# A change to a kernel

A Trainium2 kernel in raw Bass. Each change is traced through the code before it is run; then its result is given, and at the end why.

## The kernel

This version passes the check below. Parts that the changes do not touch are left out, as marked.

~~~python
from contextlib import ExitStack
import numpy as np
import concourse.bass as bass
from concourse import mybir
P = 128
B = 32
H, D = 16, 8
BLK = 8
GB = 4
G = B // GB
GT = GB * P
E0, HID = 8, 512
NE = E0 + 1
HB = HID // P
E1, H1 = 8, 32
SLOTS = 4
RING = 4
# ... lines 18 to 25 stand in the diff
ACT = mybir.ActivationFunctionType
F32 = mybir.dt.float32
BF16 = mybir.dt.bfloat16
U32 = mybir.dt.uint32
AX = mybir.AxisListType.X
def wait(eng, sem, value):
    if not (isinstance(value, int) and value <= 0):
        eng.wait_ge(sem, value)
# ... lines 34 to 41 left out
def has_group(i, par, ahead):
    return not isinstance(i, int) or 2 * i + par + ahead < G
def batch_steps(eng, step):
    for k in range(RING):
        step(0, k)
# ... lines 47 to 53 stand in the diff
class Kernel:
    def __init__(self, nc, ins, out):
        self.nc, self.ins, self.out = nc, ins, out
        self.ctx = ExitStack()
        self.open_sems = []
    def sb(self, name, shape, dtype=F32):
        return self.ctx.enter_context(self.nc.sbuf_tensor(name, shape, dtype))
    def sem(self, name):
        self.open_sems.append(self.nc.alloc_semaphore(name=name))
        return self.open_sems[-1]
# ... lines 64 to 67 left out
    def wait_apart(self, eng, *counts):
        counts = [(sem, value if isinstance(value, int) else eng.to_reg(value)) for sem, value in counts]
        eng.wait_ge(self.const_done, CONSTS)
        for sem, value in counts:
            wait(eng, sem, value)
    def sems(self, prefix, names):
        return {n: self.sem(f"{prefix}_{n}") for n in names.split()}
    def build(self):
        nc = self.nc
        with self.ctx:
# ... lines 78 to 80 left out
            self.big = self.sb("big", [P, 2 * SLOTS * BLK * GT // 2])
            big16 = self.big[:].bitcast(BF16).rearrange("p (w s n) -> p w s n", w=2, s=SLOTS)
            self.stack = [big16[:, w] for w in range(2)]
            self.scratch = self.sb("scratch", [P, RING * 2 * BLK * P // 2])
            sc = self.scratch[:]
            self.c_in = sc[:, 0:2 * GT].rearrange("p (r n) -> p r n", r=2)
            self.cT = sc[:, 2 * GT:4 * GT].rearrange("p (r n) -> p r n", r=2)
            self.xT = sc[:, 4 * GT:6 * GT].rearrange("p (r n) -> p r n", r=2)
            self.xn = sc[:, 6 * GT:7 * GT]
            self.hat = sc[:, 7 * GT:8 * GT]
            st = sc.bitcast(BF16).rearrange("p (r w b t) -> p r w b t", r=RING, w=2, b=BLK)
            self.q_st = [st[:, r, 0] for r in range(RING)]
            self.k_high = self.sb("k_high", [P, RING, BLK, P], BF16)
            self.k_st = [(st[:, r, 1], self.k_high[:, r]) for r in range(RING)]
            self.temp = self.sb("temp", [P, 4, GT])
            self.attn_w = self.sb("attn_w", [P, 6, P])
# ... lines 97 to 102 stand in the diff
            self.consts()
            self.attention(0)
            self.ffn0()
            self.renew_semaphores()
            self.attention(1)
            self.ffn1()
    def consts(self):
        nc = self.nc
        done = self.const_done = nc.alloc_semaphore(name="const_done")
        ii = self.sb("iota_int", [P, 8], mybir.dt.int32)
        with nc.Block() as block:
            @block.gpsimd
            def _(pool):
                nc.gpsimd.memset(self.ident[:], 0.0).then_inc(done, 1)
                pool.wait_ge(done, 1)
                nc.gpsimd.affine_select(out=self.ident[:], in_=self.ident[:], compare_op=ALU.not_equal, fill=1.0,
                                        base=0, pattern=[[-1, P]], channel_multiplier=1).then_inc(done, 1)
                nc.gpsimd.iota(ii[:], pattern=[[1, 8]], base=0, channel_multiplier=0).then_inc(done, 1)
                pool.wait_ge(done, 3)
# ... lines 122 to 127 stand in the diff
        for j in range(GB):
            last = self.nc.tensor.transpose(self.psum[:, bank, j * P:(j + 1) * P], src[:, j * P:(j + 1) * P],
                                            self.ident[:])
        return last
# ... lines 132 to 144 stand in the diff
            bn = sb("bn", [P, GB, 6])
            mv = sb("mv", [P, GB, 2])
            veps = sb("veps", [P, GB])
            rstd = sb("rstd", [P, GB])
# ... lines 149 to 155 stand in the diff
            y = sb("y", [P, P])
            yT = sb("yT", [P, P])
            w_q, w_qs, w_k, w_ks, w_v, w_o = (self.attn_w[:, n] for n in range(6))
            t1, t2, rot, rest = (self.temp[:, n] for n in range(4))
            cos4 = self.rope_t[:, 0:1].to_broadcast([P, GB, P])
            sin4 = self.rope_t[:, 1:2].to_broadcast([P, GB, P])
# ... lines 162 to 168 stand in the diff
                @block.sync
                def _(sp):
                    sp.dma_start(self.attn_w[:], self.ins[f"attn_w{l}"]).then_inc(s["w_in"], 16)
                    if rope:
                        sp.dma_start(self.rope_t[:], self.ins["rope"]).then_inc(s["w_in"], 16)
                    def stack(g, slot, first):
                        sp.wait_ge(s["high"], 2 * g + 2)
# ... lines 176 to 182 stand in the diff
                        for w, terms in enumerate((Q_TERMS, K_TERMS)):
                            for par in range(2):
                                for t, part in enumerate(terms):
                                    r0 = 64 * par + 8 * t
                                    sp.dma_start(self.stack[w][r0:r0 + 8, slot],
                                                 self.parts[w][64 * par:64 * par + 64, part, bass.ts(g, GT)],
                                                 ).then_inc(s["stacked"], 16)
                    for g in range(SLOTS):
                        stack(g, g, True)
                    with sp.Fori(SLOTS, G) as g:
# ... lines 193 to 203 stand in the diff
                        pool.wait_ge(s["veps"], g + 1)
                        nc.gpsimd.tensor_tensor(rstd[:], veps[:], self.half[:, 0:GB], ALU.pow).then_inc(s["rstd"], 1)
                    def low(n, w, g):
# ... lines 207 to 213 stand in the diff
                        if has_group(i, par, 1):
                            inverse_std(g + 1)
                        low(2 * g, 0, g)
# ... lines 217 to 245 stand in the diff
                                                    ALU.subtract).then_inc(s["split_b"], 1)
                            self.wait_apart(pool, (s["split_b"], b + 1))
                            nc.gpsimd.tensor_copy(nm_parts[:, r, :, 1], nm_rest[:]).then_inc(s["split_c"], 1)
                            pool.wait_ge(s["split_c"], b + 1)
                            nc.gpsimd.tensor_tensor(nm_parts[:, r, :, 2], nm_rest[:], nm_parts[:, r, :, 1],
                                                    ALU.subtract).then_inc(s["split"], 1)
                    batch_steps(pool, step)
                @block.scalar
                def _(act):
                    def load(g, par):
# ... lines 256 to 258 left out
                        act.dma_start(four(self.c_in[:, par]), self.ins["ctx"][:, bass.ts(g, GB)],
                                      ).then_inc(c_in[par], 16)
                    def inputs(g, par):
                        act.wait_ge(s["xn_tr"], g + 1)
                        wait(act, s["q_mm"], g - 1)
                        if rope:
                            wait(act, s["qs_mm"], g - 1)
                        nc.scalar.activation(self.xT[:, par], ps[:, XN_BANK], ACT.Copy).then_inc(s["xT"], 1)
                        act.wait_ge(s["c_tr"], g + 1)
                        wait(act, s["v_mm"], g - 1)
                        nc.scalar.activation(self.cT[:, par], ps[:, C_BANK], ACT.Copy).then_inc(s["cT"], 1)
                    def split(n, w, g):
                        src = rot if rope else ps[:, (Q_BANK, K_BANK)[w]]
                        act.wait_ge(s["rot"] if rope else s[("q_mm", "k_mm")[w]], n + 1 if rope else g + 1)
                        nc.scalar.activation(self.parts[w][:, 0, bass.ts(g, GT)], src, ACT.Copy).then_inc(s["high"], 1)
                        act.wait_ge(s["rest"], n + 1)
                        nc.scalar.activation(self.parts[w][:, 1, bass.ts(g, GT)], rest, ACT.Copy).then_inc(s["mid"], 1)
# ... lines 276 to 278 left out
                    def project(i, par):
                        g = 2 * i + par
                        if has_group(i, par, 2):
                            act.wait_ge(s["c_tr"], g + 1)
# ... lines 283 to 285 left out
                        split(2 * g, 0, g)
                        split(2 * g + 1, 1, g)
                        act.wait_ge(s["v_mm"], g + 1)
                        nc.scalar.activation(self.v[:, bass.ts(g, GB)], four(ps[:, V_BANK]), ACT.Copy,
                                             ).then_inc(s["v_out"], 1)
                    group_steps(act, project)
                    def stage(i, k):
                        act.wait_ge(s["stacked"], 16 * 24 * (i + 1))
                        slot = i % SLOTS
                        q, kk = (self.stack[w][:, slot].rearrange("p (b j t) -> p j b t", b=BLK, j=GB)[:, k]
                                 for w in range(2))
                        act.dma_start(self.q_st[k], q).then_inc(staged[k], 16)
                        for par in range(2):
                            act.dma_start(self.k_st[k][par][64 * par:64 * par + 64], kk[64 * par:64 * par + 64],
                                          ).then_inc(staged[k], 16)
                    act.wait_ge(s["v_mm"], G)
                    act.wait_ge(s["low"], 2 * G)
                    stage(0, 0)
# ... lines 304 to 316 stand in the diff
                            wait(act, s["pv"], n - 1)
                            nc.scalar.activation(pt[:, unit].rearrange("p a b t -> p (a b t)"),
# ... lines 319 to 338 stand in the diff
                    def norm(g, par, loads):
                        if l == 0:
                            dve.wait_ge(x_in[par], 16 * loads)
                        for j in range(GB):
                            last = nc.vector.bn_stats(bn[:, j], self.x[:, 4 * g + j])
                        last.then_inc(s["stats"], 1)
                        self.wait_apart(dve, (s["stats"], g + 1), (s["rstd"], g))
                        for j in range(GB):
                            last = nc.vector.bn_aggr(mv[:, j], bn[:, j])
                        last.then_inc(s["mv"], 1)
                        dve.wait_ge(s["mv"], g + 1)
                        dve.wait_ge(s["rstd"], g + 1)
                        wait(dve, s["xn_tr"], g)
                        for j in range(GB):
                            last = nc.vector.tensor_scalar(self.xn[:, j * P:(j + 1) * P], self.x[:, 4 * g + j],
                                                           mv[:, j, 0:1], rstd[:, j:j + 1], ALU.subtract, ALU.mult)
                        last.then_inc(s["xn"], 1)
                    def remainder(n, w, g):
                        mm, mms = (("q_mm", "qs_mm"), ("k_mm", "ks_mm"))[w]
                        banks = ((Q_BANK, QS_BANK), (K_BANK, KS_BANK))[w]
                        if rope:
                            dve.wait_ge(s[mm], g + 1)
                            nc.vector.tensor_tensor(four(t1), four(ps[:, banks[0]]), cos4, ALU.mult).then_inc(s["t1"], 1)
                            dve.wait_ge(s[mms], g + 1)
                            nc.vector.tensor_tensor(four(t2), four(ps[:, banks[1]]), sin4, ALU.mult).then_inc(s["t2"], 1)
# ... lines 364 to 366 left out
                            nc.vector.tensor_tensor(rot, t1, t2, ALU.add).then_inc(s["rot"], 1)
# ... lines 368 to 373 left out
                    dve.wait_ge(s["w_in"], 32 if rope else 16)
# ... lines 375 to 383 left out
                    nc.vector.memset(ps[:, PV_BANK], 0.0).then_inc(s["zeroed"], 1)
                    for r in range(RING):
                        last = nc.vector.memset(self.k_st[r][0][64:P].bitcast(F32), 0.0)
                    last.then_inc(s["zeroed"], 1)
                    def step(i, k):
# ... lines 389 to 402 stand in the diff
                            nc.vector.reciprocal(rden[:], sums[:, :, D]).then_inc(s["den"], 1)
                            dve.wait_ge(s["den"], b - 2)
                            wait(dve, s["y_tr"], b - 3)
# ... lines 406 to 417 stand in the diff
                    def transposes(g, par, loads):
                        pe.wait_ge(s["xn"], g + 1)
                        wait(pe, s["xT"], g)
                        self.transpose_in(pe, XN_BANK, self.xn).then_inc(s["xn_tr"], 1)
                        pe.wait_ge(c_in[par], 16 * loads)
                        wait(pe, s["cT"], g)
                        self.transpose_in(pe, C_BANK, self.c_in[:, par]).then_inc(s["c_tr"], 1)
                    def project_one(bank, weight, rhs, done):
                        nc.tensor.matmul(ps[:, bank], weight, rhs, start=True, stop=True).then_inc(s[done], 1)
                    pe.wait_ge(s["w_in"], 32 if rope else 16)
                    transposes(0, 0, 1)
                    def project(i, par):
                        g = 2 * i + par
                        pe.wait_ge(s["xT"], g + 1)
                        wait(pe, s["rest"], 2 * g)
                        project_one(Q_BANK, w_q, self.xT[:, par], "q_mm")
                        if rope:
                            project_one(QS_BANK, w_qs, self.xT[:, par], "qs_mm")
                        if has_group(i, par, 1):
                            transposes(g + 1, 1 - par, i + (par + 1) // 2 + 1)
                        pe.wait_ge(s["cT"], g + 1)
                        project_one(K_BANK, w_k, self.cT[:, par], "k_mm")
                        if rope:
                            project_one(KS_BANK, w_ks, self.cT[:, par], "ks_mm")
                        wait(pe, s["v_out"], g)
                        for j in range(GB):
                            last = nc.tensor.matmul(ps[:, V_BANK, j * P:(j + 1) * P], self.cT[:, par, j * P:(j + 1) * P],
                                                    w_v, start=True, stop=True)
                        last.then_inc(s["v_mm"], 1)
                    group_steps(pe, project)
                    pe.wait_ge(s["rest"], 2 * G)
                    pe.wait_ge(s["zeroed"], 2)
# ... lines 450 to 518 stand in the diff
        s = self.sems("f0", """w1_in w2_in small_in stats mv veps rstd hat sq sveps srstd xn xn_tr xT logit_mm prob
            top8 idx idxf m0 m1 mask picked total rtot comb comb_tr combT up relu down acc""")
        UP_BANK, DOWN_BANK, T_BANK, MISC_BANK = 0, 4, 6, 7
        w1 = self.big[:, 0:NE * HID].rearrange("p (e n) -> p e n", e=NE)
        w2 = self.big[:, NE * HID:2 * NE * HID].rearrange("p (e b n) -> p e b n", e=NE, b=HB)
        hid = self.big[:, 2 * NE * HID:2 * NE * HID + 2 * HB * GT].rearrange("p (r b n) -> p r b n", r=2, b=HB)
        with ExitStack() as local:
            def sb(name, shape, dtype=F32):
                return local.enter_context(nc.sbuf_tensor(f"f0_{name}", shape, dtype))
# ... lines 528 to 532 left out
            mv = sb("mv", [P, GB, 2])
            veps = sb("veps", [P, GB])
            rstd = sb("rstd", [P, GB])
# ... lines 536 to 550 left out
            hat, xn, xT = self.hat, self.xn, self.xT
# ... lines 552 to 555 left out
            with nc.Block() as block:
                @block.sync
                def _(sp):
                    for dst, name in ((b1, "f0_b1"), (b2, "f0_b2"), (rw, "f0_rw"), (nw, "f0_nw")):
                        sp.dma_start(dst[:], self.ins[name]).then_inc(s["small_in"], 16)
                    sp.dma_start(w1, self.ins["f0_w1"]).then_inc(s["w1_in"], 16)
                    sp.dma_start(w2, self.ins["f0_w2"]).then_inc(s["w2_in"], 16)
                @block.gpsimd
                def _(pool):
                    def roots(g):
                        self.wait_apart(pool, (s["mv"], g + 1))
                        nc.gpsimd.tensor_scalar(veps[:], mv[:, :, 1], EPS_LN, None, ALU.add).then_inc(s["veps"], 1)
                        pool.wait_ge(s["veps"], g + 1)
                        nc.gpsimd.tensor_tensor(rstd[:], veps[:], self.half[:, 0:GB], ALU.pow).then_inc(s["rstd"], 1)
                        self.wait_apart(pool, (s["sq"], g + 1))
                        nc.gpsimd.tensor_scalar(sveps[:], sq[:], 1.0 / P, EPS_RMS, ALU.mult, ALU.add,
                                                ).then_inc(s["sveps"], 1)
                        pool.wait_ge(s["sveps"], g + 1)
                        nc.gpsimd.tensor_tensor(srstd[:], sveps[:], self.half[:, 0:GB], ALU.pow,
# ... lines 575 to 578 left out
                def _(act):
                    def squares(g):
                        act.wait_ge(s["hat"], g + 1)
                        wait(act, s["srstd"], g)
                        for j in range(GB):
                            last = nc.scalar.activation(cols(xn, j), cols(hat, j), ACT.Square,
                                                        accum_out=sq[:, j:j + 1])
                        last.then_inc(s["sq"], 1)
                    def copy_xT(g, par):
                        act.wait_ge(s["xn_tr"], g + 1)
                        wait(act, s["up"], NE * HB * (g - 1))
                        nc.scalar.activation(xT[:, par], ps[:, T_BANK], ACT.Copy, scale=nw[:, 0:1]
                                             ).then_inc(s["xT"], 1)
# ... lines 592 to 596 left out
                    def copy_combT(g, par):
                        act.wait_ge(s["comb_tr"], g + 1)
                        wait(act, s["down"], NE * (g - 1))
                        nc.scalar.activation(combT[:, par], ps[0:NE, MISC_BANK], ACT.Copy).then_inc(s["combT"], 1)
# ... lines 601 to 626 left out
                def _(dve):
                    def norm1(g):
                        for j in range(GB):
                            last = nc.vector.bn_stats(bn[:, j], self.x[:, 4 * g + j])
                        last.then_inc(s["stats"], 1)
                        self.wait_apart(dve, (s["stats"], g + 1), (s["rstd"], g))
                        for j in range(GB):
                            last = nc.vector.bn_aggr(mv[:, j], bn[:, j])
                        last.then_inc(s["mv"], 1)
                        dve.wait_ge(s["mv"], g + 1)
                        dve.wait_ge(s["rstd"], g + 1)
                        wait(dve, s["sq"], g)
                        for j in range(GB):
                            last = nc.vector.tensor_scalar(cols(hat, j), self.x[:, 4 * g + j], mv[:, j, 0:1],
                                                           rstd[:, j:j + 1], ALU.subtract, ALU.mult)
                        last.then_inc(s["hat"], 1)
                    def norm2(g):
# ... lines 644 to 646 left out
                        wait(dve, s["xn_tr"], g)
                        for j in range(GB):
                            last = nc.vector.tensor_scalar(cols(xn, j), cols(hat, j), srstd[:, j:j + 1], None,
                                                           ALU.mult)
                        last.then_inc(s["xn"], 1)
                    def route(g, par):
# ... lines 653 to 668 left out
                        nc.vector.tensor_tensor(mask[:], m0[:], m1[:], ALU.add).then_inc(s["mask"], 1)
                        dve.wait_ge(s["mask"], g + 1)
                        nc.vector.tensor_tensor(picked[:], mask[:], prob[:], ALU.mult).then_inc(s["picked"], 1)
                        nc.vector.scalar_tensor_tensor(total[:], top8[:, :, 0], EPS_TOP, top8[:, :, 1], ALU.add,
                                                       ALU.add).then_inc(s["total"], 1)
# ... lines 674 to 680 left out
                    def accumulate(n, g, par, e):
                        dve.wait_ge(s["down"], n + 1)
                        bank = DOWN_BANK + (par + e) % 2
                        for j in range(GB):
                            if e < E0:
                                last = nc.vector.scalar_tensor_tensor(
                                    self.x[:, 4 * g + j], ps[:, bank, j * P:(j + 1) * P], comb[:, par, j, e:e + 1],
                                    self.x[:, 4 * g + j], ALU.mult, ALU.add)
                            else:
                                last = nc.vector.tensor_tensor(self.x[:, 4 * g + j], ps[:, bank, j * P:(j + 1) * P],
                                                               self.x[:, 4 * g + j], ALU.add)
# ... lines 692 to 713 left out
                def _(pe):
                    def transposes(g):
                        pe.wait_ge(s["xn"], g + 1)
                        wait(pe, s["xT"], g)
                        self.transpose_in(pe, T_BANK, xn).then_inc(s["xn_tr"], 1)
                    def logits(g, par):
                        pe.wait_ge(s["xT"], g + 1)
                        wait(pe, s["combT"], g)
                        for j in range(GB):
                            last = nc.tensor.matmul(ps[:, MISC_BANK, j * E0:(j + 1) * E0], cols(xT[:, par], j), rw[:],
# ... lines 724 to 732 left out
                    def up(n, par, e):
                        for hb in range(HB):
                            wait(pe, s["relu"], HB * (n - 1) + hb + 1)
                            nc.tensor.matmul(ps[:, UP_BANK + hb], w1[:, e, hb * P:(hb + 1) * P], xT[:, par],
# ... lines 737 to 773 left out
    def ffn1(self):
        nc, ps = self.nc, self.psum
        s = self.sems("f1", """w_in w_folded fold_mm bias expand stats mv veps rstd xt xstats xmv xveps xrstd xh
            xt_tr xh_tr xtT xhT logit_mm logit top8 idx idxf mask mask_tr maskT mask16 up gelu spread hm down out
            out_dma""")
        XT_BANK, XH_BANK, UP_BANK, SPREAD_BANK, DOWN_BANK, MISC_BANK = 0, 1, 2, 4, 6, 7
        NB1 = E1 * H1 // P
        xt, xh = self.xn, self.hat
        xtT, xhT = self.xT, self.cT
        with ExitStack() as local:
            def sb(name, shape, dtype=F32):
                return local.enter_context(nc.sbuf_tensor(f"f1_{name}", shape, dtype))
# ... lines 786 to 797 left out
            mv = sb("mv", [P, 2, GB, 2])
            veps = sb("veps", [P, 2, GB])
            rstd = sb("rstd", [P, 2, GB])
# ... lines 801 to 811 left out
            with nc.Block() as block:
                @block.sync
                def _(sp):
                    pairs = ((w1, "f1_w1"), (lns, "f1_lns"), (lnb, "f1_lnb"), (b1, "f1_b1"), (w2, "f1_w2"),
                             (b2, "f1_b2"), (wg, "f1_wg"), (expand, "f1_expand"))
                    for dst, name in pairs:
                        sp.dma_start(dst[:], self.ins[name]).then_inc(s["w_in"], 16)
                    with sp.Fori(0, G) as g:
                        sp.wait_ge(s["out"], g + 1)
                        sp.dma_start(self.out[:, bass.ts(g, GB)], self.x[:, bass.ts(g, GB)]).then_inc(s["out_dma"], 16)
                    sp.wait_ge(s["out_dma"], 16 * G)
                @block.gpsimd
                def _(pool):
                    def inverse_std(g, which, ready, add, done):
                        self.wait_apart(pool, (s[ready], g + 1))
                        nc.gpsimd.tensor_scalar(veps[:, which], mv[:, which, :, 1], EPS_LN, None, ALU.add,
                                                ).then_inc(s[add], 1)
                        pool.wait_ge(s[add], g + 1)
                        nc.gpsimd.tensor_tensor(rstd[:, which], veps[:, which], self.half[:, 0:GB], ALU.pow,
                                                ).then_inc(s[done], 1)
                    with pool.Fori(0, G) as g:
                        inverse_std(g, 0, "mv", "veps", "rstd")
                        inverse_std(g, 1, "xmv", "xveps", "xrstd")
                @block.scalar
                def _(act):
                    def inputs(g):
                        act.wait_ge(s["xt_tr"], g + 1)
                        wait(act, s["logit_mm"], g)
                        nc.scalar.activation(xtT[:, 0], ps[:, XT_BANK], ACT.Copy).then_inc(s["xtT"], 1)
                        act.wait_ge(s["xh_tr"], g + 1)
                        wait(act, s["up"], 2 * g)
                        nc.scalar.activation(xhT[:, 0], ps[:, XH_BANK], ACT.Copy).then_inc(s["xhT"], 1)
                    def gelu(g, par):
                        wait(act, s["hm"], 2 * (g - 1))
                        for blk in range(NB1):
                            act.wait_ge(s["up"], 2 * g + blk + 1)
                            nc.scalar.activation(hg[:, par, blk], ps[:, UP_BANK + blk], ACT.Gelu,
                                                 bias=b1e[:, blk:blk + 1]).then_inc(s["gelu"], 1)
                    def masks(g):
                        act.wait_ge(s["mask_tr"], g + 1)
                        wait(act, s["down"], g)
                        nc.scalar.activation(maskT[:], ps[0:E1, MISC_BANK], ACT.Copy).then_inc(s["maskT"], 1)
                        wait(act, s["spread"], g)
                        nc.scalar.activation(mask16[:], ps[0:E1, MISC_BANK], ACT.Copy).then_inc(s["mask16"], 1)
                    act.wait_ge(s["w_in"], 16 * 8)
                    nc.scalar.activation(expand16[:], expand[:], ACT.Copy).then_inc(s["expand"], 1)
# ... lines 858 to 869 left out
                def _(dve):
                    def norm(g, which, src, dst, stats, mvs, ready, read, done):
                        for j in range(GB):
                            last = nc.vector.bn_stats(bn[:, which, j], src[j])
                        last.then_inc(s[stats], 1)
                        self.wait_apart(dve, (s[stats], g + 1), (s[ready], g))
                        for j in range(GB):
                            last = nc.vector.bn_aggr(mv[:, which, j], bn[:, which, j])
# ... lines 878 to 881 left out
                        for j in range(GB):
                            last = nc.vector.tensor_scalar(cols(dst, j), src[j], mv[:, which, j, 0:1],
                                                           rstd[:, which, j:j + 1], ALU.subtract, ALU.mult)
                        last.then_inc(s[done], 1)
                    def norms(g):
                        norm(g, 0, [self.x[:, 4 * g + j] for j in range(GB)], xt, "stats", "mv", "rstd", "xt_tr", "xt")
# ... lines 888 to 907 left out
                    dve.wait_ge(s["w_in"], 16 * 8)
# ... lines 909 to 913 left out
                    nc.vector.tensor_tensor(b1e[:], ps[:, DOWN_BANK, 0:NB1], b1[:], ALU.add).then_inc(s["bias"], 1)
                    route(0)
                    norms(1)
                    def step(i, par):
# ... lines 918 to 920 left out
                        for blk in range(NB1):
                            dve.wait_ge(s["gelu"], 2 * g + blk + 1)
                            nc.vector.tensor_tensor(hm[:, blk], hg[:, par, blk], ps[:, SPREAD_BANK + blk],
# ... lines 924 to 927 left out
                        nc.vector.tensor_tensor(self.x[:, bass.ts(g, GB)],
                                                ps[:, DOWN_BANK].rearrange("p (j n) -> p j n", j=GB),
                                                self.x[:, bass.ts(g, GB)], ALU.add).then_inc(s["out"], 1)
# ... lines 931 to 934 left out
                def _(pe):
# ... lines 936 to 949 left out
                    def up(g):
                        pe.wait_ge(s["xhT"], g + 1)
                        for blk in range(NB1):
                            wait(pe, s["gelu"], 2 * (g - 1) + blk + 1)
                            nc.tensor.matmul(ps[:, UP_BANK + blk],
                                             w1s[:, 4 * blk:4 * blk + 4].rearrange("p e h -> p (e h)"), xhT[:, 0],
                                             start=True, stop=True).then_inc(s["up"], 1)
                    pe.wait_ge(s["w_in"], 16 * 8)
# ... lines 958 to 968 left out
                    def step(i, par):
# ... lines 970 to 979 left out
                        for blk in range(NB1):
                            last = nc.tensor.matmul(ps[:, SPREAD_BANK + blk], expand16[:, blk * P:(blk + 1) * P],
# ... lines 982 to 988 left out
                        for j in range(GB):
                            out = ps[:, DOWN_BANK, j * P:(j + 1) * P]
                            nc.tensor.matmul(out, cols(maskT, j), b2[:], start=True, stop=False)
                            for blk in range(NB1):
                                last = nc.tensor.matmul(out, cols(hm[:, blk], j), w2[:, blk], start=False,
                                                        stop=(blk == NB1 - 1))
# ... lines 995 to 998 left out
def rope_tables():
    freqs = (np.float32(1.0) / np.float32(10000.0) ** (np.arange(0, P, 2, dtype=np.float32) / np.float32(P)))
# ... lines 1001 to 1022 left out
        return np.concatenate([a[experts], a[shared][None]], axis=0)
# ... lines 1024 to 1046 left out
~~~

## The check

Each version is built for the chip and then run in the instruction-level simulator with its race detector on. The run must end, and the outputs must be finite and agree with the reference within bounds. A version can fail by a data race, a semaphore race, a deadlock, NaN or inf, wrong values, a read of memory that it has not written, or a refusal by the build. The simulator fills memory that was never written with NaN and refuses most reads of bytes that still belong to an earlier tile.

## Change 1, to the kernel above

~~~diff
--- before.py
+++ after.py
@@ -18,8 +18,8 @@
 Q_TERMS = (0, 0, 0, 1, 1, 2)
 K_TERMS = (0, 1, 2, 0, 1, 0)
 TERM_ROWS = 8 * len(Q_TERMS)
-SCORE_ROWS = TERM_ROWS + 3
-CONSTS = 7
+MAX_ROWS = 2 * 3 * BLK
+CONSTS = 11
 SCALE = float(1.0 / np.sqrt(np.float32(D)))
 EPS_LN, EPS_RMS, EPS_TOP = 1e-5, 1e-8, 1e-6
 ALU = mybir.AluOpType
@@ -47,7 +47,7 @@
     with eng.Fori(1, B // RING - 1) as i:
         for k in range(RING):
             step(i, k)
-    for k in range(RING + 3):
+    for k in range(RING + 4):
         step(B // RING - 1 + k // RING, k % RING)
 def has_batch(i, k, off):
     return not isinstance(i, int) or 0 <= RING * i + k + off < B
@@ -97,6 +97,7 @@
             self.rope_t = self.sb("rope_t", [P, 2, P])
             self.ident = self.sb("ident", [P, P])
             self.ident16 = self.sb("ident16", [P, P], BF16)
+            self.select = self.sb("select", [MAX_ROWS, 2, BLK, P], BF16)
             self.half = self.sb("half", [P, 8])
             self.iota8 = self.sb("iota8", [P, 8])
             self.psum = self.ctx.enter_context(nc.psum_tensor("psum", [P, 8, 512], F32))
@@ -122,6 +123,12 @@
                 nc.gpsimd.tensor_copy(self.ident16[:], self.ident[:]).then_inc(done, 1)
                 nc.gpsimd.tensor_copy(self.iota8[:], ii[:]).then_inc(done, 1)
                 nc.gpsimd.memset(self.half[:], -0.5).then_inc(done, 1)
+                nc.gpsimd.memset(self.select[:], 0.0).then_inc(done, 1)
+                for part in range(3):
+                    pool.wait_ge(done, 7 + part)
+                    nc.gpsimd.affine_select(out=self.select[:], in_=self.select[:], compare_op=ALU.not_equal,
+                                            fill=1.0, base=-BLK * part, pattern=[[-3 * BLK, 2], [-1, BLK], [0, P]],
+                                            channel_multiplier=1).then_inc(done, 1)
                 nc.gpsimd.memset(self.k_high[0:64].rearrange("p r b t -> p (r b t)").bitcast(F32), 0.0,
                                  ).then_inc(done, 1)
     def transpose_in(self, pe, bank, src, **kw):
@@ -132,13 +139,12 @@
     def attention(self, l):
         nc, ps = self.nc, self.psum
         rope = l == 0
-        s = self.sems(f"a{l}", """w_in ones_set stats mv veps rstd xn xn_tr c_tr xT cT q_mm qs_mm k_mm ks_mm v_mm
+        s = self.sems(f"a{l}", """w_in cleared stats mv veps rstd xn xn_tr c_tr xT cT q_mm qs_mm k_mm ks_mm v_mm
             t1 t2 rot high rest mid low v_out stacked zeroed p1 negmax split_a split_b split_c split nm_tr nm_out
             p2 exps v_st pv u_out u_tr den y y_tr yT o_mm x_add""")
         x_in = [self.sem(f"a{l}_x_in{r}") for r in range(2)]
         c_in = [self.sem(f"a{l}_c_in{r}") for r in range(2)]
         staged = [self.sem(f"a{l}_staged{r}") for r in range(RING)]
-        nm_rows = [self.sem(f"a{l}_nm_rows{r}") for r in range(2)]
         with ExitStack() as local:
             def sb(name, shape, dtype=F32):
                 return local.enter_context(nc.sbuf_tensor(f"a{l}_{name}", shape, dtype))
@@ -149,7 +155,7 @@
             negmax = sb("negmax", [P, 2, 2, BLK])
             nm_rest = sb("nm_rest", [P, 2, BLK])
             nm_parts = sb("nm_parts", [P, 2, 2, 3, BLK], BF16)
-            nm_T = sb("nm_T", [TERM_ROWS, 2, P], BF16)
+            nm_T = sb("nm_T", [MAX_ROWS, 2, P], BF16)
             v_st = sb("v_st", [P, 2, H, D + 1])
             u = sb("u", [P, 4, P])
             rden = sb("rden", [P, H])
@@ -162,7 +168,7 @@
             pt = self.temp[:].rearrange("p (r a) n -> p r (a n)", r=2).rearrange("p r (a b t) -> p r a b t", a=2, b=4)
             XN_BANK, C_BANK, Q_BANK, QS_BANK, K_BANK, KS_BANK, V_BANK = range(7)
             P1_BANK, P2_BANK, PV_BANK, TAIL_BANK = 0, 2, 6, 7
-            tail16 = ps[:, TAIL_BANK].bitcast(BF16)
+            nm_psum = ps[0:MAX_ROWS, TAIL_BANK].bitcast(BF16)[:, 4 * P:5 * P]
             def four(ap):
                 return ap.rearrange("p (b t) -> p b t", b=GB)
             with nc.Block() as block:
@@ -176,7 +182,7 @@
                         sp.wait_ge(s["mid"], 2 * g + 2)
                         sp.wait_ge(s["low"], 2 * g + 2)
                         if first:
-                            sp.wait_ge(s["ones_set"], g + 1)
+                            sp.wait_ge(s["cleared"], g + 1)
                         else:
                             self.wait_apart(sp, *((staged[r], 48 * (g - SLOTS + 1)) for r in range(RING)))
                         wait(sp, s["stacked"], 16 * 24 * g)
@@ -193,11 +199,10 @@
                         stack(g, g - SLOTS, False)
                 @block.gpsimd
                 def _(pool):
-                    def ones(g):
-                        two_ones = float(np.array([0x3F803F80], np.uint32).view(np.float32)[0])
-                        for w, value in enumerate((0.0, two_ones)):
-                            last = nc.gpsimd.memset(self.stack[w][:, g].bitcast(F32), value)
-                        last.then_inc(s["ones_set"], 1)
+                    def clear(g):
+                        for w in range(2):
+                            last = nc.gpsimd.memset(self.stack[w][:, g].bitcast(F32), 0.0)
+                        last.then_inc(s["cleared"], 1)
                     def inverse_std(g):
                         self.wait_apart(pool, (s["mv"], g + 1))
                         nc.gpsimd.tensor_scalar(veps[:], mv[:, :, 1], EPS_LN, None, ALU.add).then_inc(s["veps"], 1)
@@ -207,7 +212,7 @@
                         pool.wait_ge(s["mid"], n + 1)
                         nc.gpsimd.tensor_tensor(self.parts[w][:, 2, bass.ts(g, GT)], rest,
                                                 self.parts[w][:, 1, bass.ts(g, GT)], ALU.subtract).then_inc(s["low"], 1)
-                    ones(0)
+                    clear(0)
                     inverse_std(0)
                     def project(i, par):
                         g = 2 * i + par
@@ -217,29 +222,21 @@
                         low(2 * g + 1, 1, g)
                     group_steps(pool, project)
                     for g in range(1, SLOTS):
-                        ones(g)
+                        clear(g)
                     for r in range(2):
                         last = nc.gpsimd.memset(v_st[:, r, :, D:D + 1], 1.0)
                     last.then_inc(s["v_st"], 1)
                     pool.wait_ge(s["v_out"], G)
                     def step(i, k):
                         b = 4 * i + k
-                        p1, p2 = has_batch(i, k, 0), has_batch(i, k, -2)
                         if has_batch(i, k, -1):
-                            r = (k - 1) % 2
-                            self.wait_apart(pool, (s["nm_out"], b))
-                            for par in range(2):
-                                pool.dma_start(self.q_st[(k - 1) % RING][64 * par + TERM_ROWS:64 * par + SCORE_ROWS]
-                                               .rearrange("p b t -> p (b t)"),
-                                               nm_T[24 * par:24 * par + 24, r]).then_inc(nm_rows[r], 16)
-                        if p2:
-                            self.wait_apart(pool, (s["pv"], 2 * (b - 3)))
-                            nc.gpsimd.tensor_copy(v_st[:, k % 2, :, 0:D],
-                                                  self.v[:, b - 2].rearrange("p (h d) -> p h d", h=H),
+                            self.wait_apart(pool, (s["pv"], 2 * (b - 2)))
+                            nc.gpsimd.tensor_copy(v_st[:, (k - 1) % 2, :, 0:D],
+                                                  self.v[:, b - 1].rearrange("p (h d) -> p h d", h=H),
                                                   ).then_inc(s["v_st"], 1)
-                        if p1:
+                        if has_batch(i, k, 0):
                             r = k % 2
-                            self.wait_apart(pool, (s["negmax"], 2 * b + 2), (s["nm_tr"], b - 1))
+                            self.wait_apart(pool, (s["negmax"], 4 * b + 4), (s["nm_tr"], b - 1))
                             nc.gpsimd.tensor_copy(nm_parts[:, r, :, 0], negmax[:, r]).then_inc(s["split_a"], 1)
                             pool.wait_ge(s["split_a"], b + 1)
                             nc.gpsimd.tensor_tensor(nm_rest[:], negmax[:, r], nm_parts[:, r, :, 0],
@@ -304,13 +301,6 @@
                     stage(0, 1)
                     def step(i, k):
                         b = 4 * i + k
-                        p1, p2 = has_batch(i, k, 0), has_batch(i, k, -2)
-                        if has_batch(i, k, -1):
-                            r = (k - 1) % 2
-                            act.wait_ge(s["nm_tr"], b)
-                            if has_batch(i, k, -3):
-                                act.wait_ge(nm_rows[r], 32 * (2 * i + (k - 3) // 2 + 1))
-                            nc.scalar.activation(nm_T[:, r], tail16[0:TERM_ROWS, 0:P], ACT.Copy).then_inc(s["nm_out"], 1)
                         def exp(unit):
                             n = 2 * (b - 2) + unit
                             act.wait_ge(s["p2"], n + 1)
@@ -319,20 +309,23 @@
                                                  ps[:, P2_BANK + 2 * unit:P2_BANK + 2 * unit + 2]
                                                  .rearrange("p a n -> p (a n)"),
                                                  ACT.Exp, scale=SCALE).then_inc(s["exps"], 1)
-                        if p2:
+                        if has_batch(i, k, -3):
+                            act.wait_ge(s["pv"], 2 * (b - 3) + 2)
+                            wait(act, s["u_tr"], b - 3)
+                            nc.scalar.activation(u[:], four(ps[:, PV_BANK]), ACT.Copy).then_inc(s["u_out"], 1)
+                        if has_batch(i, k, -2):
                             exp(0)
+                            exp(1)
+                        if has_batch(i, k, 2):
+                            stage(i + (k + 2) // 4, (k + 2) % 4)
+                        if has_batch(i, k, -1):
+                            act.wait_ge(s["nm_tr"], b)
+                            wait(act, s["p2"], 2 * (b - 3) + 2)
+                            nc.scalar.activation(nm_T[:, (k - 1) % 2], nm_psum, ACT.Copy).then_inc(s["nm_out"], 1)
                         if has_batch(i, k, -3):
                             act.wait_ge(s["y_tr"], b - 2)
                             wait(act, s["o_mm"], b - 3)
                             nc.scalar.activation(yT[:], ps[:, TAIL_BANK, 0:P], ACT.Copy).then_inc(s["yT"], 1)
-                        if p2:
-                            exp(1)
-                        if has_batch(i, k, 2):
-                            stage(i + (k + 2) // 4, (k + 2) % 4)
-                        if p2:
-                            act.wait_ge(s["pv"], 2 * (b - 2) + 2)
-                            wait(act, s["u_tr"], b - 2)
-                            nc.scalar.activation(u[:], four(ps[:, PV_BANK]), ACT.Copy).then_inc(s["u_out"], 1)
                     batch_steps(act, step)
                 @block.vector
                 def _(dve):
@@ -389,14 +382,23 @@
                         b = 4 * i + k
                         r = k % 2
                         def maxima(unit):
-                            dve.wait_ge(s["p1"], 2 * b + unit + 1)
+                            half, par = unit // 2, unit % 2
+                            dve.wait_ge(s["p1"], 4 * b + unit + 1)
                             if unit == 0:
                                 wait(dve, s["split"], b - 1)
-                            nc.vector.tensor_reduce(negmax[:, r, :, 4 * unit:4 * unit + 4],
-                                                    ps[:, P1_BANK:P1_BANK + 2].rearrange("p a (b t) -> p a b t", b=4),
+                            nc.vector.tensor_reduce(negmax[:, r, par, 4 * half:4 * half + 4],
+                                                    ps[:, P1_BANK + par].rearrange("p (b t) -> p b t", b=4),
                                                     AX, ALU.max, negate=True).then_inc(s["negmax"], 1)
                         if has_batch(i, k, 0):
                             maxima(0)
+                            maxima(1)
+                        if has_batch(i, k, -4):
+                            dve.wait_ge(s["o_mm"], b - 3)
+                            nc.vector.tensor_tensor(self.x[:, b - 4], ps[:, TAIL_BANK, P:2 * P], self.x[:, b - 4],
+                                                    ALU.add).then_inc(s["x_add"], 1)
+                        if has_batch(i, k, 0):
+                            maxima(2)
+                            maxima(3)
                         if has_batch(i, k, -3):
                             dve.wait_ge(s["u_tr"], b - 2)
                             sums = ps[:, TAIL_BANK].rearrange("p (h n) -> p h n", h=H)
@@ -406,12 +408,6 @@
                             nc.vector.tensor_tensor(y[:].rearrange("p (h d) -> p h d", h=H), sums[:, :, 0:D],
                                                     rden[:].unsqueeze(2).to_broadcast([P, H, D]),
                                                     ALU.mult).then_inc(s["y"], 1)
-                        if has_batch(i, k, 0):
-                            maxima(1)
-                        if has_batch(i, k, -3):
-                            dve.wait_ge(s["o_mm"], b - 2)
-                            nc.vector.tensor_tensor(self.x[:, b - 3], ps[:, TAIL_BANK, P:2 * P], self.x[:, b - 3],
-                                                    ALU.add).then_inc(s["x_add"], 1)
                     batch_steps(dve, step)
                 @block.tensor
                 def _(pe):
@@ -450,69 +446,73 @@
                     def step(i, k):
                         b = 4 * i + k
                         r2 = (k - 2) % RING
-                        def scores(bank, unit, stat, mov):
+                        def p1(half):
+                            if half == 0:
+                                pe.wait_ge(staged[k], 48 * (i + 1))
+                            for par in range(2):
+                                unit = 2 * half + par
+                                wait(pe, s["negmax"], 4 * b + unit - 1)
+                                for j in range(4):
+                                    last = nc.tensor.matmul(ps[:, P1_BANK + par, j * P:(j + 1) * P],
+                                                            self.q_st[k][:, 4 * half + j],
+                                                            self.k_st[k][par][:, 4 * half + j], start=True, stop=True)
+                                last.then_inc(s["p1"], 1)
+                        def p2(half):
+                            if half == 0:
+                                pe.wait_ge(s["nm_out"], b - 1)
+                            wait(pe, s["exps"], 2 * (b - 3) + half + 1)
                             for par in range(2):
                                 for j in range(4):
-                                    last = nc.tensor.matmul(ps[:, bank + par, j * P:(j + 1) * P],
-                                                            stat[par][:, 4 * unit + j], mov[par][:, 4 * unit + j],
-                                                            start=True, stop=True)
-                            return last
-                        def p1(unit):
-                            if unit == 0:
-                                pe.wait_ge(staged[k], 48 * (i + 1))
-                            wait(pe, s["negmax"], 2 * b + unit)
-                            scores(P1_BANK, unit, [self.q_st[k]] * 2, self.k_st[k]).then_inc(s["p1"], 1)
-                        def p2(unit):
-                            if unit == 0:
-                                pe.wait_ge(nm_rows[k % 2], 32 * (2 * i + (k - 2) // 2 + 1))
-                            wait(pe, s["exps"], 2 * (b - 3) + unit + 1)
-                            scores(P2_BANK + 2 * unit, unit, self.k_st[r2], [self.q_st[r2]] * 2).then_inc(s["p2"], 1)
-                        def pv(unit):
-                            n = 2 * (b - 2) + unit
-                            if unit == 0:
-                                pe.wait_ge(s["v_st"], b)
-                                wait(pe, s["u_out"], b - 2)
-                            pe.wait_ge(s["exps"], n + 1)
+                                    blk, out = 4 * half + j, ps[:, P2_BANK + 2 * half + par, j * P:(j + 1) * P]
+                                    nc.tensor.matmul(out, self.k_st[r2][par][:, blk], self.q_st[r2][:, blk],
+                                                     start=True, stop=False)
+                                    last = nc.tensor.matmul(out, self.select[:, par, blk], nm_T[:, k % 2],
+                                                            start=False, stop=True)
+                            last.then_inc(s["p2"], 1)
+                        def pv(half, c, r):
+                            if half == 0:
+                                pe.wait_ge(s["v_st"], c + 2)
+                                wait(pe, s["u_out"], c)
+                            pe.wait_ge(s["exps"], 2 * c + half + 1)
                             for par in range(2):
                                 for j in range(4):
                                     last = nc.tensor.matmul(ps[32 * j:32 * j + D + 1, PV_BANK,
-                                                               (2 * par + unit) * P:(2 * par + unit + 1) * P],
-                                                            v_st[:, k % 2, 8 * par + 4 * unit + j],
-                                                            pt[:, unit, par, j], start=True, stop=True,
+                                                               (2 * par + half) * P:(2 * par + half + 1) * P],
+                                                            v_st[:, r, 8 * par + 4 * half + j],
+                                                            pt[:, half, par, j], start=True, stop=True,
                                                             tile_position=(0, 32 * j))
                             last.then_inc(s["pv"], 1)
                         if has_batch(i, k, 0):
                             p1(0)
-                        if has_batch(i, k, -1):
-                            self.wait_apart(pe, (s["split"], b), (s["x_add"], b - 3))
-                            nc.tensor.transpose(tail16[0:TERM_ROWS, 0:P],
-                                                nm_parts[:, (k - 1) % 2].rearrange("p a n b -> p (a n b)"),
-                                                self.ident16[:]).then_inc(s["nm_tr"], 1)
+                        if has_batch(i, k, -3):
+                            pv(1, b - 3, (k - 3) % 2)
+                        if has_batch(i, k, -4):
+                            pe.wait_ge(s["yT"], b - 3)
+                            nc.tensor.matmul(ps[:, TAIL_BANK, P:2 * P], yT[:], w_o, start=True, stop=True
+                                             ).then_inc(s["o_mm"], 1)
                         if has_batch(i, k, -2):
                             p2(0)
+                        if has_batch(i, k, 0):
+                            p1(1)
                         if has_batch(i, k, -3):
                             pe.wait_ge(s["u_out"], b - 2)
-                            if has_batch(i, k, -1):
-                                pe.wait_ge(s["nm_out"], b)
                             wait(pe, s["x_add"], b - 3)
+                            if has_batch(i, k, -2):
+                                wait(pe, s["nm_out"], b - 1)
                             for n in range(4):
                                 last = nc.tensor.transpose(ps[:, TAIL_BANK, n * P:(n + 1) * P], u[:, n], self.ident[:])
                             last.then_inc(s["u_tr"], 1)
-                        if has_batch(i, k, 0):
-                            p1(1)
                         if has_batch(i, k, -2):
-                            pv(0)
+                            pv(0, b - 2, k % 2)
+                            p2(1)
                         if has_batch(i, k, -3):
                             pe.wait_ge(s["y"], b - 2)
+                        if has_batch(i, k, -1):
+                            self.wait_apart(pe, (s["split"], b), (s["nm_out"], b - 1))
+                            nc.tensor.transpose(nm_psum, nm_parts[:, (k - 1) % 2].rearrange("p a n b -> p (a n b)"),
+                                                self.ident16[:]).then_inc(s["nm_tr"], 1)
+                        if has_batch(i, k, -3):
                             nc.tensor.transpose(ps[:, TAIL_BANK, 0:P], y[:], self.ident[:]).then_inc(s["y_tr"], 1)
-                        if has_batch(i, k, -2):
-                            p2(1)
-                        if has_batch(i, k, -3):
-                            pe.wait_ge(s["yT"], b - 2)
-                            nc.tensor.matmul(ps[:, TAIL_BANK, P:2 * P], yT[:], w_o, start=True, stop=True
-                                             ).then_inc(s["o_mm"], 1)
-                        if has_batch(i, k, -2):
-                            pv(1)
                     batch_steps(pe, step)
     def ffn0(self):
         nc, ps = self.nc, self.psum
~~~

### Trace

1. Hunks, in order.
- Constants: `SCORE_ROWS` goes, `MAX_ROWS` = 48, `CONSTS` 7 to 11.
- `batch_steps`: tail of `RING + 4` steps, so b runs to 35.
- New SBUF `select`, [48, 2, 8, 128] bf16.
- `consts`: a memset and three `affine_select` on `select`.
- Semaphore `ones_set` renamed `cleared`; `nm_rows` removed.
- `nm_T` has 48 rows, as before.
- `nm_psum`: bf16 columns 512:640 of bank 7, partitions 0:48.
- SP waits on `cleared`; `clear` zeroes both stacks.
- Pool step: the DMA of `nm_T` into `q_st` goes, the `v_st` copy comes one step earlier, `negmax` counts 4 a batch.
- ACT step reordered: `u` copy, two exps, stage, `nm_T` copy, `yT` copy.
- DVE step: four maxima on banks 0 and 1, `x_add` at offset -4.
- PE step: `p1` per bank, `p2` with a second matmul, new order of the bank 7 writes.

2. `const_done`. Three increments, then `ident16`, `iota8`, `half`, the `select` memset: 7. Part 0 waits for 7, part 1 for 8, part 2 for 9, and `k_high` makes 11, equal to `CONSTS`. Each wait equals the number of increments issued before it, so it needs all of them. `select` adds 4 KiB a partition; the total cannot be formed, as `x`, `v` and `parts` are left out.

3. Values. The fill lands where p - 8·part - 24·par - blk = 0. `nm_parts` flattens as (a n b), so row 24·par + 8·part + blk of `nm_T` holds that part of the negated maximum. The second matmul adds the three parts along the query columns. PE reaches `p2` after `wait_apart`, which waits for `CONSTS`.

4. PSUM flags in `p2`. The pairs run start, accumulate, start, accumulate in one bank. The Trainium skill, "PSUM — Partial Sum Buffer", states that a first matmul clears bits over the bank and leaves data. Pair j is finished before pair j+1 clears, and matmuls complete in program order, so each sum is whole.

5. Counts. `p1` unit u waits for `negmax` 4b+u-1, the reduce of unit u-2 on the same bank. `v_st`: memset 1, batch c gives c+2, as `pv` waits. The copy for batch c waits for `pv` 2c-2, both halves of batch c-2. `pv(1, b - 3)` issues before `pv(0, b - 2)`, so `pv` counts 2c+half+1. `exp` n waits for `pv` n-1, the last reader of `pt[:, unit]`. All agree.

6. Deadlock? Step b=5 by hand. PE `pv(1, 2)` needs `exps` 6, from ACT step 4. ACT's `u` copy needs `pv` 6, then gives `u_out` 3. `o_mm` needs `yT` 2 and `p2(0)` needs `nm_out` 4, both from ACT step 4. `p1(1)` needs DVE `maxima(0)` and `maxima(1)`. `u_tr` needs `x_add` 2, which needs `o_mm` 2, issued earlier. `pv(0, 3)` needs `exp(0)`, whose `p2` 7 is issued. `y` 3 needs `u_tr` 3. `nm_tr` needs `split` 5 from Pool step 4. Step 35 runs only `o_mm` and `x_add` 32. No cycle appears.

7. Staging. With `nm_rows` gone, is `q_st[(k+2)%4]` rewritten while read? `stage` follows `exp(1)`, whose `act.wait_ge(s["p2"], n + 1)` covers both `p2` of batch b-2, the last readers of that slot. For b=0, 1 the slots 2, 3 hold no batch yet. Closed by that wait.

8. Bank 7, PE step b in order.
- `o_mm` writes columns 128:256 after `yT` b-3. That was ACT's last instruction of step b-1. The scalar queue is strict FIFO, and `nm_out` b-1 came before it. DVE's `y` b-3 was awaited a step earlier.
- `u_tr` writes the whole bank after `x_add` b-3 and `nm_out` b-1. The `yT` read was awaited before `o_mm`.
- `nm_tr` writes fp32 columns 256:320, which hold `sums`. `pe.wait_ge(s["y"], b - 2)` stands before it, so DVE has finished reading.
- `y_tr` follows `nm_tr` with no wait between them.

9. Does a read overlap `y_tr`? Take b=5. The transpose into `nm_psum` completes and `nm_tr` becomes 5. ACT waits `act.wait_ge(s["nm_tr"], b)` and `p2` 6, long met, then reads `nm_psum`: bank 7, partitions 0:48. PE meanwhile issues `nc.tensor.transpose(ps[:, TAIL_BANK, 0:P], y[:], self.ident[:])`, writing bank 7 on all 128 partitions. Its waits in this step include `y` 3, `split` 5 and `nm_out` 4, the copy of step 4. The copy of step 5 gives `nm_out` 5, which PE first awaits in step 6. ACT's `act.wait_ge(s["y_tr"], b - 2)` stands after the `nm_T` copy, so it does not hold it either.

10. Do the disjoint bytes save it? The read covers fp32 columns 256:320 and the write 0:128, but quadrants 0 and 1 are shared. The Trainium skill, "PSUM — Partial Sum Buffer", states that two engines on one bank and quadrant collide even at disjoint columns. The removed code had `pe.wait_ge(s["nm_out"], b)` before the next write of bank 7; the new code waits for `b - 1` only. Both offsets -1 and -3 hold for b = 3 to 32, so the unordered pair first arises at b=3. ACT may arrive late, after `exp(1)`, but timing is no ordering.

11. Remaining places. The `nm_T[:, (k - 1) % 2]` rewrite waits for `p2` 2(b-3)+2, both readers of batch b-3. `nm_parts` is rewritten after `nm_tr` b-1, the transpose of batch b-2. DVE's `x_add` read of bank 7 follows `o_mm`, which follows the ACT reads of step b-1. The `yT` write waits for `o_mm` b-3. `nm_psum` starts at byte 1024 with an even run of 128 bf16, so each pair is an aligned word. Rows 48 to 63 of each stack half are now zero on both sides and add nothing.

12. Weighing. Counts, values and liveness close on printed lines. SBUF space cannot be summed and would stop the build first, but the growth is small. The one open fault is the ACT read of `nm_psum` against the PE write `y_tr` in bank 7, unordered on every step from b=3 to 32. The bytes differ, so the forecast rests on the bank conflict being counted as a race: the expected first failure is a data race.

Verdict before the run: it fails with a data race (chance of passing: 24 in 100).

### Result

The version failed with a data race.

~~~text
PsumBankConflict: PSUM bank conflict (core 0): Activation READ(psum) and the earlier PE WRITE(psum) both use PSUM bank 7, partitions 0-31, and nothing orders them: the earlier instruction is PE instruction #288 and engine Activation is only synchronized with PE instructions through #287.
Prior Instruction I-2411 :  PE Matmult out=[dt.float32@psum_set+3584:[[4096, 128], [1, 128]]] in=[dt.float32@ident_set:[[128, 128], [1, 128]], dt.float32@a0_y_set:[[128, 128], [1, 128]]] start_tensor_calc=True stop_tensor_calc=True is_transpose=True tile_size=(128, 128) tile_position=(0, 0)  update:S[a0_y_tr]++1
Current Instruction I-1064 : ACT Activation wait:S[a0_p2]>=2 out=[dt.bfloat16@a0_nm_T_set:[[256, 48], [1, 128]]] in=[dt.bfloat16@psum_set+7680:[[8192, 48], [1, 128]], 0, 1, 0] func=ActivationFunctionType.Copy  update:S[a0_nm_out]++1
~~~

## Trying a fix

Step 9 found this fault: PE #288 is `y_tr`, the ACT read is the `nm_T` copy, and `a0_p2` >= 2 gives b=3. A repair must order `y_tr` after that copy; swapping the two transposes would set `nm_tr` against the `yT` read.

~~~diff
--- before.py
+++ after.py
@@ -513,4 +513,6 @@
                                                 self.ident16[:]).then_inc(s["nm_tr"], 1)
                         if has_batch(i, k, -3):
+                            if has_batch(i, k, -1):
+                                pe.wait_ge(s["nm_out"], b)
                             nc.tensor.transpose(ps[:, TAIL_BANK, 0:P], y[:], self.ident[:]).then_inc(s["y_tr"], 1)
                     batch_steps(pe, step)
~~~

The copy of step b raises `nm_out` to b, so `y_tr` now follows the read. The new wait could deadlock, but ACT reaches that copy through `u`, both exps and `stage`, which need only `pv`, `p2` and `nm_tr` issued before it, and finished stacking. Steps 33 and 34 make no copy and need no wait. The other bank 7 accesses appear ordered; a fault hidden behind the first remains the main risk. Chance of passing: 84 in 100.

The patched version passed the check.

The pass confirms the order added at `y_tr` and shows no deadlock; the patched version was not run on a chip. It cures the fault and gives up the overlap of that transpose with the copy. Two claims need correcting. A swap would be safe: the copy awaits `nm_tr` b, which PE would then finish after `y_tr`, and ACT's `yT` read comes after the copy. So a repair need not put `y_tr` after the copy; the swap is untested. "need only" omits `wait(act, s["u_tr"], b - 3)`, met by an earlier step.

## Why change 1 failed

The deciding rule stands in the message and in the Trainium skill, "PSUM — Partial Sum Buffer": two engines on one bank and quadrant must be ordered, disjoint columns included. That page reports a collision error and wrong read data, so a run on a chip could end with that error or with wrong data when the two overlap in time (not run). In steps 3 to 32 of the kernel before the change, `pe.wait_ge(s["nm_out"], b)` held the next write of bank 7 until the copy ended.

The trace in hindsight. The forecast was right. Steps 9 and 10 decided it, and both hold. The trace named no second fault. The result settles both doubts of step 12: the build accepted the SBUF total, which step 2 could not form because the shapes were left out, and a bank conflict at disjoint columns counts as a race.

To carry over. When a change reorders several uses of one PSUM bank, list each access to that bank and check that every two from different engines that share a 32-partition quadrant are ordered, directly or through a chain of waits, even at disjoint columns and even where both only read. A wait on the read's own producer does not cover the PE instruction issued next.
